# A change to a kernel

A Trainium2 kernel in raw Bass. Each change is traced through the code before it is run; then its result is given, and at the end why.

## The inputs

From the reference program:

~~~python
kernel_name = 'mk_seq_postln_d1_jaxref_r4_1a4246'
~~~

The reference program's inputs, by name, type and shape:

~~~text
L0_attn_hidden_states: float32 [16, 512, 256]
L0_attn_Wq: float32 [256, 256]
L0_attn_Wk: float32 [256, 256]
L0_attn_Wv: float32 [256, 256]
L0_attn_Wb: float32 [4, 256]
L0_attn_qconv_w: float32 [256, 4]
L0_attn_kconv_w: float32 [256, 4]
L0_attn_vconv_w: float32 [256, 4]
L0_attn_fir_short_w: float32 [4, 64, 3]
L0_attn_fir_long_w: float32 [4, 64, 63]
L0_attn_gate_w1: float32 [512, 288]
L0_attn_gate_b1: float32 [512]
L0_attn_gate_w2: float32 [16, 512]
L0_attn_log_temp: float32 [4]
L0_attn_base_bias: float32 [4, 4]
L0_attn_floor_raw: float32 [4, 4]
L0_attn_onorm_w: float32 [64]
L0_attn_Wo: float32 [256, 256]
L0_ffn_router_w: float32 [256, 8]
L0_ffn_router_b: float32 [8]
L0_ffn_we_gate: float32 [8, 256, 256]
L0_ffn_we_up: float32 [8, 256, 256]
L0_ffn_we_down: float32 [8, 256, 256]
~~~

## The kernel

This version passes the check below. Parts that the changes do not touch are left out, as marked.

~~~python
from contextlib import ExitStack
import concourse.bass as bass
from concourse import mybir
F32 = mybir.dt.float32
F32R = mybir.dt.float32r
BF16 = mybir.dt.bfloat16
U32 = mybir.dt.uint32
I32 = mybir.dt.int32
ALU = mybir.AluOpType
ACT = mybir.ActivationFunctionType
AX = mybir.AxisListType
P = 128
BATCH, SEQ, D = 16, 512, 256
HEADS, DH = 4, 64
TOKENS = BATCH * SEQ
TILES = TOKENS // P
TPB = SEQ // P
CH = D // P
PAIRS = BATCH // 2
PT = 2 * TPB
# ... lines 21 to 26 left out
def need(eng, sem, value):
    if isinstance(value, int) and value <= 0:
        return
    eng.wait_ge(sem, value)
# ... lines 31 to 33 left out
        eng.nop(nofuse=True)
# ... lines 35 to 41 left out
def conv_and_fir(nc, t):
    G = BATCH * CH
    HALF = P // 2
    TB, RV, NF, XB, LAG = 8, 4, 3, 4, 4
# ... lines 46 to 53 left out
        def sem(name):
            sems.append(nc.alloc_semaphore(name="A_" + name))
            return sems[-1]
# ... lines 57 to 59 left out
        v_tok = sb("v_tok", [P, 2, TPB, D])
# ... lines 61 to 74 left out
        conv = part(2 * SEQ).rearrange("p (u n) -> p u n", u=2)
# ... lines 76 to 171 left out
                def project(n):
                    s, m = n // CH, n % CH
                    pe.wait_ge(x_in[s % XB], 16 * (s // XB + 1))
                    need(pe, taps, 3 * (n - 1))
                    for c in range(CH):
                        mm = nc.tensor.matmul(ps_x[n % 2][:], wv[:, c, m * P:(m + 1) * P],
                                              x_t[:, s % XB, c, :], start=c == 0, stop=c == CH - 1)
                    mm.then_inc(projected, 1)
# ... lines 180 to 324 left out
LANE = 32
PATHS = 4
HID_CH = GATE_HID // P
BLK = 32
# ... lines 329 to 339 left out
def delta_and_gate(nc, t, keep):
    with ExitStack() as ctx:
# ... lines 342 to 345 left out
        def sem(name):
            return ctx.enter_context(nc.semaphore("B_" + name))
# ... lines 348 to 355 left out
        before = sb("before", [P, P], BF16); ones = sb("ones", [P, P], BF16)
# ... lines 357 to 359 left out
        conv = sb("conv", [P, 2, SEQ]); sq = sb("sq", [P, 2, SEQ])
        kraw = sb("kraw", [P, CH, PTOK]); k_t = sb("k_t", [P, CH, PTOK]); q_t = sb("q_t", [P, CH, PTOK])
        k_tok = sb("k_tok", [P, PT, D])
# ... lines 363 to 365 left out
        a_sb, at_t = area[:, 0], area[:, 1]
        mt = area[:, 2].rearrange("p t h s -> p (t h) s")
        z = sb("z", [P, BLK, BLK]); zt = sb("zt", [P, BLK, BLK])
        xf = sb("xf", [P, UNITS, 2 * BLK])
        s_bd = sb("s_bd", [P, 4, P])
        r_sb = sb("r_sb", [P, 2, HEADS, DH]); u_sb = sb("u_sb", [P, 2, HEADS, DH])
        v_tok = sb("v_tok", [P, PT, D]); delta = sb("delta", [P, PT, D])
# ... lines 373 to 375 left out
        bnst = sb("bn", [P, PT, PATHS, HEADS, 6]); dm = sb("dm", [P, PT, STATS // 2]); gst = sb("gst", [P, PT, 3, STATS])
        st_t = sb("st_t", [3 * STATS, SEQ], F32R)
        lg = sb("lg", [P, UNITS, PATHS]); s32 = sb("s32", [P, UNITS]); r32 = sb("r32", [P, UNITS])
        o_t = sb("o_t", [P, 2, CH, SEQ])
        lbn = sb("lbn", [P, PT, 6]); mv = sb("mv", [P, PT, 2]); rstd = sb("rstd", [P, PT]); shift = sb("shift", [P, PT])
        rl = sb("rl", [P, PT, NEXP]); mx8 = sb("mx8", [P, PT, 8]); mi8 = sb("mi8", [P, PT, 8], U32)
        ef = sb("ef", [P, PT * TOPK]); oh = sb("oh", [P, PT * TOPK, NEXP])
# ... lines 383 to 389 stand in the diff
        squares = sq[:].rearrange("p c (a b) -> p (c a) b", b=D)
        z2 = hid[:].rearrange("p c (a b) -> p (c a) b", b=2 * BLK)
        X = [ps("x0"), ps("x1")]
        B2, B3, B4, B5, SM, TR = (ps(n) for n in ("b2", "b3", "b4", "b5", "small", "turn"))
        w_in = sem("weights_in"); pool_c = sem("pool_const"); dve_c = sem("dve_const"); act_c = sem("act_const")
        xa_in, xg_in = sem("xa_in"), sem("xg_in")
        v_in = sem("v_in")
        sl_in = [sem(f"short_long_in{i}") for i in range(2)]; x_in = [sem(f"x_in{i}") for i in range(2)]
# ... lines 398 to 400 left out
        rooted, rn_ok = sem("norm_rooted"), sem("norm_ok")
        k_turned, k_kept, k_back, kt_kept = sem("k_turned"), sem("k_kept"), sem("k_back"), sem("kt_kept")
        a_mm, a_kept, at_mm, at_kept = sem("a_mm"), sem("a_kept"), sem("at_mm"), sem("at_kept")
        at_masked = sem("at_masked")
# ... lines 405 to 412 stand in the diff
        raw_mm, raw_kept = sem("raw_logits"), sem("raw_logits_kept")
        sm_dve, sm_exp = sem("softmax_dve"), sem("softmax_exp")
        mixp, mix = sem("mix_pool"), [sem(f"mix_dve{i}") for i in range(2)]
        sq_ok, rms_rt = sem("rms_squared"), sem("rms_rooted")
        o_turned, o_kept, wo_mm = sem("o_turned"), sem("o_kept"), sem("wo_mm")
        ln, ln_rt, x1_ok = sem("ln_dve"), sem("ln_rooted"), sem("x1_normed")
        x1_turned, x1_kept, rt_mm = sem("x1_turned"), sem("x1_kept"), sem("router_mm")
        rt, ranked, carried = sem("route_dve"), sem("ranked"), sem("carried")
# ... lines 421 to 425 left out
        POOL_C = 14 + 4 + 6
        SOLVE = 2 * (BLK - 2)
        LN, RT, ST = 8, 13, 10
        tails = (TR, B3)
# ... lines 430 to 432 left out
        with nc.Block() as block:
            @block.sync
            def _(sp):
# ... lines 436 to 448 left out
                def load_xa(p):
                    hold(sp, beta_mm, p)
                    hold(sp, projected, 8 * p)
                    sp.dma_start(xa[:], xd[:, :, bass.ds(p * PTOK, PTOK)]).then_inc(xa_in, 16)
# ... lines 453 to 468 left out
                def load_xg(i, b):
                    hold(sp, gate_mm, 4 * (2 * i + b))
                    sp.dma_start(xg[:], xd[:, :, bass.ds(i * PTOK + b * SEQ, SEQ)]).then_inc(xg_in, 16)
# ... lines 472 to 501 left out
                load_xa(0)
# ... lines 503 to 521 stand in the diff
                    if has_next:
                        load_paths(i + 1)
                step(0, False, True, True)
                with sp.Fori(1, PAIRS - 2) as i:
# ... lines 526 to 535 left out
            def _(pool):
# ... lines 537 to 552 left out
                pool.affine_select(out=before[:], in_=before[:], compare_op=ALU.is_gt, fill=0.0, base=0,
                                   pattern=[[1, P]], channel_multiplier=-1).then_inc(pool_c, 1)
                for h, (op, base, mul) in enumerate(((ALU.is_gt, DH, -1), (ALU.is_ge, -DH, 1))):
                    for g in range(4):
                        one = headsel[:, g, 2 * g + h:2 * g + h + 1]
# ... lines 558 to 567 stand in the diff
                    pool.affine_select(out=z[:], in_=z[:], compare_op=ALU.is_gt, fill=0.0, base=0,
                                       pattern=[[1, BLK], [-1, BLK]], channel_multiplier=0).then_inc(masked, 1)
                    pool.wait_ge(masked, 2 * p + 1)
                    pool.nop(nofuse=True)
                    pool.affine_select(out=z[:], in_=z[:], compare_op=ALU.not_equal, fill=1.0, base=0,
# ... lines 573 to 578 stand in the diff
                                       pattern=[[0, UNITS], [1, P]], channel_multiplier=-1).then_inc(at_masked, 1)
                def mix_pool(i, b):
                    half = 2 * i + b
                    p3 = lambda k: lg[:, 16 * b:16 * b + 16, k:k + 1].to_broadcast([P, 16, DH])
# ... lines 583 to 588 left out
                    pool.wait_ge(mixp, 3 * half + 2)
                    pool.tensor_tensor(sh[:, b], sh[:, b], tmp[:], ALU.add).then_inc(mixp, 1)
                def scatter(i):
                    pool.wait_ge(rt, RT * (i + 1))
                    pool.nop(nofuse=True)
# ... lines 594 to 612 stand in the diff
                step(PAIRS - 1, True, False)
                pool.wait_ge(scattered, 16 * PT * TOPK * (PAIRS - 1))
            @block.tensor
# ... lines 616 to 622 stand in the diff
# ... lines 623 to 634 left out
                def select(p, g):
                    pe.wait_ge(squared, 8 * p + g + 1)
                    for j in range(TPB):
                        i = mm(SM[j * LANE:(j + 1) * LANE, 0:P], headsel[:, g % 4, :], sq[:, g % 2, j * P:(j + 1) * P],
                               start=g % 4 == 0, stop=g % 4 == 3, skip_group_check=True)
                    i.then_inc(selected, 1)
                def turn_norms(p, kq):
                    hold(pe, rooted, 2 * p + kq + 1)
# ... lines 643 to 648 stand in the diff
                                i = mm(SM[j * LANE:(j + 1) * LANE, (2 + b) * P:(3 + b) * P], wb[:, c, :],
                                       xa[:, c, b * SEQ + j * P:b * SEQ + (j + 1) * P], start=c == 0, stop=c == CH - 1,
                                       skip_group_check=True)
                    i.then_inc(beta_mm, 1)
                def turn_betas(p):
                    pe.wait_ge(beta_th, p + 1)
                    for b in range(2):
                        i = nc.tensor.transpose(SM[:, (2 + b) * P:(3 + b) * P], th[:, b * P:(b + 1) * P], ident[:])
                    i.then_inc(beta_turned, 1)
# ... lines 658 to 672 left out
                def at_products(p, jj):
                    for c in range(4):
                        s = slice((2 * jj + c // 2) * P, (2 * jj + c // 2 + 1) * P)
                        for par in range(2):
                            i = mm(quad[2 * (jj % 2) + par][:, c * P:(c + 1) * P], k_t[hp(par), c % 2, s],
                                   q_t[hp(par), c % 2, s], start=True, stop=True)
# ... lines 679 to 685 stand in the diff
                    turn_k(p, 1)
                    turn_norms(p, 0)
                    project(p, 5)
# ... lines 689 to 716 left out
                    for jj in range(4):
                        if jj < 2:
                            pe.wait_ge(a_kept, 8 * p + 6 + 2 * jj)
# ... lines 720 to 726 stand in the diff
                    pe.wait_ge(x_back, 128 * (i + 1))
# ... lines 728 to 764 left out
                    for n_, bank in enumerate((B4, B5, B2, B3)):
                        for u in range(8 * n_, 8 * n_ + 8):
                            w = mm(bank[0:64, (u % 8) * 64:(u % 8 + 1) * 64], xf[0:64, u, :], z2[0:64, u, :],
                                   start=True, stop=True)
# ... lines 769 to 830 stand in the diff
# ... lines 831 to 855 left out
                def turn_logits(i, b, has_prev, has_next):
# ... lines 857 to 859 left out
                    if has_prev and b == 0:
                        pe.wait_ge(rt, RT * (i - 1) + 8)
                    hold(pe, raw_kept, half + 1)
                    for j in range(TPB):
                        o = 128 + (b * TPB + j) * 16
# ... lines 865 to 871 stand in the diff
                            if b:
                                pe.wait_ge(o_kept, 4 * i + m + 1)
                            for j in range(TPB):
                                w = nc.tensor.transpose(tails[m][:, j * P:(j + 1) * P], lo[:, b, j, m * P:(m + 1) * P], ident[:])
                            w.then_inc(o_turned, 1)
                def project_out(i, b):
# ... lines 878 to 908 left out
                def rank(i):
# ... lines 910 to 912 left out
                    mm(SM[:, at:end], before[:], m_bf[:].rearrange("p t e -> p (t e)"), start=True, stop=False,
                       skip_group_check=True)
                    for j in range(PT - 1):
                        mm(SM[:, at + NEXP * (j + 1):end].rearrange("p (t e) -> p t e", e=NEXP), ones[:],
                           m_bf[:, j:j + 1, :].to_broadcast([P, PT - 1 - j, NEXP]), start=False, stop=False,
                           skip_group_check=True)
# ... lines 919 to 936 stand in the diff
# ... lines 937 to 940 left out
                    for b in range(2):
# ... lines 942 to 954 stand in the diff
# ... lines 955 to 960 left out
            def _(act):
# ... lines 962 to 969 left out
                def group_a(p, g):
                    gg = g % 4
# ... lines 972 to 977 stand in the diff
                    b, m = gg // CH, gg % CH
                    dst = (kraw if g < 4 else q_t)[:, m, b * SEQ:(b + 1) * SEQ]
# ... lines 980 to 987 stand in the diff
                    need(act, selected, 8 * p + g - 1)
                    A(sq[:, g % 2], dst, ACT.Square).then_inc(squared, 1)
                def root_squares(p, kq):
                    act.wait_ge(selected, 8 * p + 4 * kq + 4)
                    if kq:
                        act.wait_ge(norms_turned, 2 * p + 1)
                    else:
                        need(act, norms_turned, 2 * p)
                    A(nr[:], SM[:, 0:P], ACT.Sqrt, bias=eps6[:, 0:1]).then_inc(rooted, 1)
                def keep_routes(i):
# ... lines 998 to 1000 left out
                    A(route[:], TR[:, 0:2 * P], ACT.Copy).then_inc(rt_kept, 1)
                def tanh(p):
                    act.wait_ge(beta_mm, p + 1)
                    need(act, beta_turned, p)
# ... lines 1005 to 1012 stand in the diff
                        A(k_t[:, j % CH, (j // CH) * SEQ:(j // CH + 1) * SEQ], (B5, B4)[j % 2][:], ACT.Copy).then_inc(kt_kept, 1)
                    group_b(p, 4)
# ... lines 1015 to 1028 left out
                def merge(i, k):
# ... lines 1030 to 1048 left out
                    else:
# ... lines 1050 to 1071 stand in the diff
                    half = 2 * i + b
                    act.wait_ge(st_turned, half + 1)
                    need(act, gate_mm, 4 * half)
                    A(st_t[:], TR[0:3 * STATS, :], ACT.Copy).then_inc(st_kept, 1)
# ... lines 1076 to 1081 left out
                def rms(i, b):
# ... lines 1083 to 1086 left out
                    A(squares, lo[:, b], ACT.Square).then_inc(sq_ok, 1)
# ... lines 1088 to 1096 stand in the diff
                    rms(i, 0)
                    if has_next:
                        merge(i + 1, 3)
# ... lines 1100 to 1111 stand in the diff
                def apply_norm(i):
# ... lines 1113 to 1117 left out
                def keep_x1(i, b):
                    act.wait_ge(wo_mm, 4 * (i + 1))
# ... lines 1120 to 1134 stand in the diff
                    else:
# ... lines 1136 to 1146 stand in the diff
                    keep_x1(PAIRS - 1, b)
                keep_routes(PAIRS - 1)
            @block.vector
            def _(dve):
# ... lines 1151 to 1161 left out
                V.tensor_scalar(floor16[:], floor16[:], 0.05, None, ALU.mult).then_inc(dve_c, 1)
                V.tensor_scalar(itemp[:], itemp[:], 1e-4, None, ALU.add).then_inc(dve_c, 1)
                dve.wait_ge(dve_c, 7)
                V.reciprocal(itemp[:], itemp[:]).then_inc(dve_c, 1)
# ... lines 1166 to 1172 stand in the diff
                    gg = g % 4
                    dve.wait_ge(tap3, 8 * p + g + 1)
                    for k in range(1, TAPS):
                        need(dve, taps, 24 * p + 3 * g + k - 1)
                        V.scalar_tensor_tensor(conv[:, g % 2, k:], X[g % 2][:, :SEQ - k],
                                               cw[:, g // 4, gg % CH, 3 - k:4 - k], conv[:, g % 2, k:],
                                               ALU.mult, ALU.add).then_inc(taps, 1)
# ... lines 1180 to 1192 left out
                def stage1b(p, last=None, first=False):
# ... lines 1194 to 1198 left out
                    tanh = SM[:, 2 * P:4 * P].rearrange("p (t r) -> p t r", r=LANE)[:, :, 0:HEADS]
                    V.tensor_scalar(beta[:], tanh, 0.5, 0.5, ALU.mult, ALU.add).then_inc(beta_ok, 1)
# ... lines 1201 to 1207 stand in the diff
                        jj, par = n_ // 2, n_ % 2
                        ts = slice(2 * jj, 2 * jj + 2)
# ... lines 1210 to 1264 left out
                def bn(s, k):
                    for b in range(2):
                        n_ = b * TPB + s
                        src = (sh[:, b, s], lo[:, b, s], v_tok[:, n_], delta[:, n_])[k]
                        for h in range(HEADS):
                            w = V.bn_stats(bnst[:, n_, (0, 1, 3, 2)[k], h, :], src[:, h * DH:(h + 1) * DH])
                    return w
                def recur(i, has_prev, has_next):
                    vv = v_tok[:].rearrange("p (b t) c -> p b t c", t=TPB)
# ... lines 1274 to 1335 stand in the diff
                    c = ST * i
                    dve.wait_ge(st_dve, c + 1)
                    need(dve, st_turned, 2 * i)
                    V.tensor_tensor(g[:, :, :, 0], f[:, :, :, 1], f[:, :, :, 4], ALU.add).then_inc(st_dve, 1)
                    V.tensor_tensor(dm[:], f[:, :, :, 1], f[:, :, :, 4], ALU.subtract).then_inc(st_dve, 1)
# ... lines 1341 to 1400 left out
                def scale_mix(i, b):
                    r = r32[:, 16 * b:16 * b + 16]
                    dve.wait_ge(rms_rt, 2 * i + b + 1)
                    V.reciprocal(r, s32[:, 16 * b:16 * b + 16]).then_inc(mix[b], 1)
# ... lines 1405 to 1413 stand in the diff
                    weigh(i, 1)
# ... lines 1415 to 1422 left out
                    scale_mix(i, 0)
# ... lines 1424 to 1429 stand in the diff
                    dve.wait_ge(x_in[b], 16 * (i + 1))
                    for j in range(2):
                        dve.wait_ge(wo_mm, 4 * i + 2 * b + j + 1)
                        V.tensor_tensor(x1[:, b, 2 * j:2 * j + 2, 0:D], x1[:, b, 2 * j:2 * j + 2, 0:D],
                                        tails[j][:].rearrange("p (t c) -> p t c", c=D), ALU.add).then_inc(ln, 1)
                def row_stats(i, b):
# ... lines 1436 to 1444 left out
                def scale_norm(i):
                    dve.wait_ge(ln_rt, i + 1)
                    V.reciprocal(rstd[:], rstd[:]).then_inc(ln, 1)
                    dve.wait_ge(ln, LN * i + 7)
                    V.scalar_tensor_tensor(shift[:], mv[:, :, 0], -1.0, rstd[:], ALU.mult, ALU.mult).then_inc(ln, 1)
# ... lines 1450 to 1480 left out
                def place(i):
# ... lines 1482 to 1488 left out
                    dve.wait_ge(rt, c + 9)
                    V.tensor_reduce(slot_f[:], oh[:], AX.X, ALU.add).then_inc(rt, 1)
                    dve.wait_ge(rt, c + 10)
                    dve.nop(nofuse=True)
                    V.tensor_copy(slot_u[:], slot_f[:]).then_inc(rt, 1)
# ... lines 1494 to 1506 stand in the diff
                        solver(i + 1)
                    else:
# ... lines 1509 to 1519 stand in the diff
                    row_stats(end, b)
                scale_norm(end)
# ... lines 1522 to 1533 left out
        def sem(name):
            return ctx.enter_context(nc.semaphore("C_" + name))
# ... lines 1536 to 1565 left out
        w_in, pool_c, idx, counted = keep["experts_in"], sem("pool_const"), sem("tables"), sem("counted")
# ... lines 1567 to 1742 left out
                def step(j, u):
                    if not isinstance(j, int) or j + 1 < NMOE:
                        keep_x(j + 1, 1 - u)
                    if not isinstance(j, int) or j > 1:
                        keep_a(j - 2, u)
                    silu(j, u)
                    if not isinstance(j, int) or j > 1:
                        keep_y(j - 2, u)
# ... lines 1751 to 1870 left out
                def step(j, k):
                    if not isinstance(j, int) or j + 1 < NMOE:
                        low_x(j + 1, (k + 1) % 2)
                    if not isinstance(j, int) or j > 1:
                        low_a(j - 2, k % 2)
                    gated(j, k % 2)
                    place(j - 1, (k + 3) % 4)
# ... lines 1878 to 1921 left out
def post_norm_layer(nc, t):
# ... lines 1923 to 1930 left out
    with ExitStack() as ctx:
# ... lines 1932 to 1936 left out
        keep = {
            "area": area, "wgu": wgu, "wg": wgu[:, :, :, 0:D], "wu": wgu[:, :, :, D:GU], "wd": wd,
            "experts_in": ctx.enter_context(nc.semaphore("experts_in")),
# ... lines 1940 to 1979 left out
~~~

## The check

Each version is built for the chip and then run in the instruction-level simulator with its race detector on. The run must end, and the outputs must be finite and agree with the reference within bounds. A version can fail by a data race, a semaphore race, a deadlock, NaN or inf, wrong values, a read of memory that it has not written, or a refusal by the build. The simulator fills memory that was never written with NaN and refuses most reads of bytes that still belong to an earlier tile.

## Change 1, to the kernel above

~~~diff
--- before.py
+++ after.py
@@ -383,7 +383,7 @@
         m_bf = sb("m_bf", [P, PT, NEXP], BF16); m_sum = sb("m_sum", [P, NEXP])
         tok2 = sb("tok2", [P, PT]); slot_f = sb("slot_f", [P, PT * TOPK])
         rk = sb("rk", [P, PT, NEXP])
-        z1 = conv[:].rearrange("p c (a b) -> p (c a) b", b=BLK)
+        z1 = z
         tmp = kraw[:, 0, :].rearrange("p (t c) -> p t c", c=D)
         raw_logits = conv
         w1_in = hid[0:3 * STATS, 0, 0:GATE_HID]
@@ -405,8 +405,8 @@
         a_out, z_in, masked, solve, zt_ok = sem("a_out"), sem("z_in"), sem("z_masked"), sem("solve"), sem("zt_ok")
         x_out, xt_out, x_back = sem("x_out"), sem("xt_out"), sem("x_back")
         m_pe, m_dve, m_act = sem("merge_pe"), sem("merge_dve"), sem("merge_act")
-        s_zero, r_p, r_q, r_r1, r_r, r_u, r_ub = (sem(n) for n in (
-            "s_zero", "rec_p", "rec_q", "rec_r1", "rec_r", "rec_u", "rec_ub"))
+        r_p, r_q, r_r1, r_r, r_u, r_ub = (sem(n) for n in (
+            "rec_p", "rec_q", "rec_r1", "rec_r", "rec_u", "rec_ub"))
         r_sx, r_s, r_o, r_out = sem("rec_sx"), sem("rec_s"), sem("rec_o"), sem("rec_out")
         st_dve, st_turned, st_kept = sem("stats_dve"), sem("stats_turned"), sem("stats_kept")
         gate_mm, gelu_ok, logit_mm = sem("gate_mm"), sem("gelu_ok"), sem("logit_mm")
@@ -503,19 +503,19 @@
                 load_v(0)
                 load_paths(0)
                 solve_dmas(0)
+                load_xa(1)
                 solved_dmas(0)
-                load_xa(1)
                 def step(i, has_prev, has_next, has_after):
                     load_xg(i, 0)
                     if has_prev:
                         store_x1(i - 1)
                     if has_next:
                         solve_dmas(i + 1)
-                    load_xg(i, 1)
-                    if has_next:
-                        solved_dmas(i + 1)
                     if has_after:
                         load_xa(i + 2)
+                    load_xg(i, 1)
+                    if has_next:
+                        solved_dmas(i + 1)
                     if has_next:
                         load_v(i + 1)
                     load_x1(i)
@@ -558,10 +558,6 @@
                         pool.affine_select(out=one, in_=one, compare_op=op, fill=0.0, base=base, pattern=[[0, 1]],
                                            channel_multiplier=mul).then_inc(pool_c, 1)
                 pool.memset(m_acc[:], 0.0).then_inc(pool_c, 1)
-                def zero_state(p):
-                    need(pool, r_q, 4 * p)
-                    pool.nop(nofuse=True)
-                    pool.memset(s_bd[:], 0.0).then_inc(s_zero, 1)
                 def mask_blocks(p):
                     pool.wait_ge(z_in, 64 * (p + 1))
                     pool.nop(nofuse=True)
@@ -573,6 +569,7 @@
                                        pattern=[[1, BLK], [-1, BLK]], channel_multiplier=0).then_inc(masked, 1)
                 def mask_at(p):
                     pool.wait_ge(at_kept, 8 * (p + 1))
+                    pool.wait_ge(x_back, 128 * (p + 1))
                     pool.nop(nofuse=True)
                     flat = at_t.rearrange("p t h s -> p (t h) s")
                     pool.affine_select(out=flat, in_=flat, compare_op=ALU.is_ge, fill=0.0, base=0,
@@ -594,19 +591,19 @@
                     dispatch(pool, t, x1, slot_u, scattered)
                 pool.memset(mt[:], 0.0).then_inc(pool_c, 1)
                 pool.memset(xf[:], 0.0).then_inc(pool_c, 1)
-                zero_state(0)
-                pool.wait_ge(pool_c, POOL_C + 2)
+                pool.memset(s_bd[:], 0.0).then_inc(pool_c, 1)
+                pool.wait_ge(pool_c, POOL_C + 3)
                 mask_blocks(0)
                 mask_at(0)
                 def step(i, has_prev, has_next):
                     if has_next:
-                        zero_state(i + 1)
                         mask_blocks(i + 1)
-                        mask_at(i + 1)
                     if has_prev:
                         scatter(i - 1)
-                    for b in range(2):
-                        mix_pool(i, b)
+                    mix_pool(i, 0)
+                    if has_next:
+                        mask_at(i + 1)
+                    mix_pool(i, 1)
                 step(0, False, True)
                 with pool.Fori(1, PAIRS - 1) as i:
                     step(i, True, True)
@@ -616,7 +613,7 @@
             def _(pe):
                 mm = nc.tensor.matmul
                 pe.wait_ge(w_in, 16 * 19)
-                pe.wait_ge(pool_c, POOL_C + 2)
+                pe.wait_ge(pool_c, POOL_C + 3)
                 pe.wait_ge(dve_c, 10)
                 def project(p, g):
                     gg = g % 4
@@ -643,6 +640,9 @@
                     nc.tensor.transpose(SM[:, P:2 * P], nr[:], ident[:]).then_inc(norms_turned, 1)
                 def betas(p):
                     need(pe, beta_ok, 2 * p)
+                    need(pe, rn_ok, 2 * p)
+                    if not isinstance(p, int) or p > 1:
+                        pe.wait_ge(sm_dve, 11 * (p - 2) + 1)
                     for b in range(2):
                         for c in range(CH):
                             for j in range(TPB):
@@ -679,7 +679,6 @@
                             if c == 3:
                                 i.then_inc(at_mm, 1)
                 def stage1b(p, last=None):
-                    select(p, 3)
                     if last is not None:
                         pe.wait_ge(x1_kept, 4 * (last + 1))
                     turn_k(p, 0)
@@ -720,7 +719,8 @@
                         else:
                             pe.wait_ge(at_kept, 8 * p + 2 * (jj - 1))
                         at_products(p, jj)
-                    turn_norms(p, 1)
+                        if jj == 1:
+                            turn_norms(p, 1)
                     if last is not None:
                         rank(last)
                 def merges(i):
@@ -769,62 +769,69 @@
                         w.then_inc(m_pe, 1)
                     pe.wait_ge(m_dve, 9 * (i + 1))
                     pe.wait_ge(m_act, 9 * (i + 1))
+                def solve_rows(i, s):
+                    pe.wait_ge(r_r, 4 * i + s + 1)
+                    for c in range(8):
+                        b, h = c // 4, c % 4
+                        w = mm(B2[:, c * DH:(c + 1) * DH], mt[:, (b * TPB + s) * HEADS + h, :], r_sb[:, b, h, :],
+                               start=True, stop=True)
+                    w.then_inc(r_u, 1)
+                def from_state(i, s):
+                    pe.wait_ge(r_s, 6 * i + 2 * s)
+                    for c in range(4):
+                        b, m = c // 2, c % 2
+                        tl = slice((b * TPB + s) * P, (b * TPB + s + 1) * P)
+                        w = mm(B2[:, c * P:(c + 1) * P], k_t[:, m, tl], s_bd[:, c, :], start=True, stop=True)
+                    w.then_inc(r_p, 1)
+                    pe.wait_ge(r_out, 4 * i + s)
+                    for c in range(4):
+                        b, m = c // 2, c % 2
+                        tl = slice((b * TPB + s) * P, (b * TPB + s + 1) * P)
+                        w = mm(B4[:, c * P:(c + 1) * P], q_t[:, m, tl], s_bd[:, c, :], start=c == 0, stop=False,
+                               skip_group_check=True)
+                    w.then_inc(r_q, 1)
+                def to_state(i, s):
+                    pe.wait_ge(r_ub, 4 * i + s + 1)
+                    for c in range(4):
+                        b, m = c // 2, c % 2
+                        w = mm(B5[:, c * P:(c + 1) * P], k_tok[:, b * TPB + s, m * P:(m + 1) * P],
+                               u_sb[:, b, 2 * m:2 * m + 2, :], start=True, stop=True)
+                    w.then_inc(r_sx, 1)
+                def within(i, s):
+                    pe.wait_ge(r_ub, 4 * i + s + 1)
+                    if s == 0:
+                        pe.wait_ge(at_masked, i + 1)
+                    for c in range(8):
+                        b, h = c // 4, c % 4
+                        w = mm(B4[:, c * DH:(c + 1) * DH], at_t[:, b * TPB + s, h, :], u_sb[:, b, h, :],
+                               start=s == 0 and c == 0, stop=c == 7, skip_group_check=True)
+                    w.then_inc(r_o, 1)
                 def recur(i, has_prev, has_next):
-                    pe.wait_ge(s_zero, i + 1)
-                    for s in range(TPB):
-                        if s:
-                            pe.wait_ge(r_s, 6 * i + 2 * s)
-                        for c in range(4):
-                            b, m = c // 2, c % 2
-                            tl = slice((b * TPB + s) * P, (b * TPB + s + 1) * P)
-                            w = mm(B2[:, c * P:(c + 1) * P], k_t[:, m, tl], s_bd[:, c, :], start=True, stop=True)
-                        w.then_inc(r_p, 1)
-                        if s:
-                            pe.wait_ge(r_out, 4 * i + s)
-                        for c in range(4):
-                            b, m = c // 2, c % 2
-                            tl = slice((b * TPB + s) * P, (b * TPB + s + 1) * P)
-                            w = mm(B4[:, c * P:(c + 1) * P], q_t[:, m, tl], s_bd[:, c, :], start=c == 0, stop=False,
-                                   skip_group_check=True)
-                        w.then_inc(r_q, 1)
+                    if has_next:
+                        turn_betas(i + 1)
+                    to_state(i, 0)
+                    if has_next:
+                        project(i + 1, 1)
+                    within(i, 0)
+                    if has_prev:
+                        project_out(i - 1, 0)
+                        project_out(i - 1, 1)
+                    for s in range(1, TPB):
+                        from_state(i, s)
                         if has_next:
-                            project(i + 1, s)
-                            if s == 0:
-                                betas(i + 1)
-                            if s == 1:
-                                turn_betas(i + 1)
-                            if s:
-                                select(i + 1, s - 1)
-                        if has_prev and s == 0:
-                            project_out(i - 1, 0)
+                            project(i + 1, s + 1)
                         if has_prev and s == 3:
                             turn_x1(i - 1, 0)
-                        pe.wait_ge(r_r, 4 * i + s + 1)
-                        for c in range(8):
-                            b, h = c // 4, c % 4
-                            w = mm(B2[:, c * DH:(c + 1) * DH], mt[:, (b * TPB + s) * HEADS + h, :], r_sb[:, b, h, :],
-                                   start=True, stop=True)
-                        w.then_inc(r_u, 1)
+                        solve_rows(i, s)
+                        if has_next:
+                            select(i + 1, s - 1)
+                        if s < TPB - 1:
+                            to_state(i, s)
+                        elif has_next:
+                            select(i + 1, 3)
                         if has_prev and s == 3:
                             turn_x1(i - 1, 1)
-                        if has_next and s == 3:
-                            project(i + 1, 4)
-                        if s == 0:
-                            pe.wait_ge(at_masked, i + 1)
-                        pe.wait_ge(r_ub, 4 * i + s + 1)
-                        if s < TPB - 1:
-                            for c in range(4):
-                                b, m = c // 2, c % 2
-                                w = mm(B5[:, c * P:(c + 1) * P], k_tok[:, b * TPB + s, m * P:(m + 1) * P],
-                                       u_sb[:, b, 2 * m:2 * m + 2, :], start=True, stop=True)
-                            w.then_inc(r_sx, 1)
-                        for c in range(8):
-                            b, h = c // 4, c % 4
-                            w = mm(B4[:, c * DH:(c + 1) * DH], at_t[:, b * TPB + s, h, :], u_sb[:, b, h, :],
-                                   start=False, stop=c == 7, skip_group_check=True)
-                        w.then_inc(r_o, 1)
-                        if has_prev and s == 0:
-                            project_out(i - 1, 1)
+                        within(i, s)
                 def gate(i, b, has_next):
                     half = 2 * i + b
                     pe.wait_ge(st_dve, ST * (i + 1))
@@ -865,7 +872,6 @@
                         w = mm(SM[:, o:o + 16], raw_logits[:, b, j * P:(j + 1) * P], sel[:], start=True, stop=True)
                     w.then_inc(logit_mm, 1)
                 def turn_mix(i):
-                    need(pe, rt, RT * i)
                     for b in range(2):
                         pe.wait_ge(mix[b], 7 * (i + 1))
                         for m in range(CH):
@@ -919,18 +925,23 @@
                     mm(SM[:, at:end].rearrange("p (t e) -> p t e", e=NEXP), ones[:],
                        m_acc[:].unsqueeze(1).to_broadcast([P, PT, NEXP]), start=False, stop=True,
                        skip_group_check=True).then_inc(ranked, 1)
-                for g in range(4):
+                project(0, 0)
+                betas(0)
+                turn_betas(0)
+                for g in range(1, 5):
                     project(0, g)
-                    if g == 0:
-                        betas(0)
-                    if g == 1:
-                        turn_betas(0)
-                    if g:
-                        select(0, g - 1)
-                project(0, 4)
+                    if g > 1:
+                        select(0, g - 2)
+                select(0, 3)
                 stage1b(0)
-                merges(0)
                 def step(i, has_prev, has_next):
+                    if has_next:
+                        project(i + 1, 0)
+                        betas(i + 1)
+                    merges(i)
+                    solve_rows(i, 0)
+                    if has_prev:
+                        turn_mix(i - 1)
                     recur(i, has_prev, has_next)
                     if has_next:
                         stage1b(i + 1, i - 1 if has_prev else None)
@@ -942,13 +953,11 @@
                         gate(i, b, has_next)
                     for b in range(2):
                         turn_logits(i, b, has_prev, has_next)
-                    if has_next:
-                        merges(i + 1)
-                    turn_mix(i)
                 step(0, False, True)
                 with pe.Fori(1, PAIRS - 1) as i:
                     step(i, True, True)
                 step(PAIRS - 1, True, False)
+                turn_mix(PAIRS - 1)
                 end = PAIRS - 1
                 for b in range(2):
                     project_out(end, b)
@@ -972,6 +981,8 @@
                     act.wait_ge(projected, 8 * p + g + 1)
                     need(act, raw, 8 * p + g - 1)
                     need(act, squared, 8 * p + g - 1)
+                    if g == 0:
+                        need(act, logit_mm, 2 * (p - 1))
                     A(conv[:, g % 2], X[g % 2][:], ACT.Copy, scale=cw[:, g // 4, gg % CH, 3:4]).then_inc(tap3, 1)
                 def group_b(p, g):
                     gg = g % 4
@@ -980,8 +991,9 @@
                     act.wait_ge(taps, 24 * p + 3 * (g + 1))
                     if g == 0:
                         need(act, k_turned, 4 * p)
+                        need(act, mixp, 6 * (p - 1))
                     if g == 4:
-                        need(act, r_q, 4 * p)
+                        need(act, r_q, 3 * p)
                         need(act, at_mm, 8 * p)
                     A(dst, conv[:, g % 2], ACT.Silu).then_inc(raw, 1)
                     act.wait_ge(raw, 8 * p + g + 1)
@@ -1005,8 +1017,6 @@
                     need(act, rt_turned, p - 2)
                     A(th[:], SM[:, 2 * P:4 * P], ACT.Tanh, scale=0.5).then_inc(beta_th, 1)
                 def stage1b(p, last=None):
-                    root_squares(p, 0)
-                    group_a(p, 4)
                     group_a(p, 5)
                     for j in range(4):
                         act.wait_ge(k_back, 4 * p + j + 1)
@@ -1050,22 +1060,38 @@
                         cp(mt[0:64, 8:16, 64:128], c2(B5[0:64, :]))
                         act.wait_ge(m_pe, 14 * i + 14)
                         cp(mt[0:64, 24:32, 64:128], c2(B3[0:64, :]))
+                def keep_u(i, s):
+                    act.wait_ge(r_u, 4 * i + s + 1)
+                    A(u_sb[:].rearrange("p b h d -> p (b h d)"), B2[:], ACT.Copy).then_inc(r_ub, 1)
+                def keep_o(i):
+                    for k in range(4):
+                        b, m = k // 2, k % 2
+                        act.wait_ge(o_turned, 4 * i + k + 1)
+                        if k == 0:
+                            need(act, rt_mm, i)
+                        A(o_t[:, b, m, :], tails[m][:], ACT.Copy).then_inc(o_kept, 1)
                 def recur(i, has_prev, has_next):
-                    for s in range(TPB):
+                    if has_next:
+                        tanh(i + 1)
+                    keep_u(i, 0)
+                    if has_prev:
+                        keep_o(i - 1)
+                    if has_next:
+                        group_a(i + 1, 1)
+                        group_b(i + 1, 0)
+                    for s in range(1, TPB):
                         if has_next:
-                            group_a(i + 1, s)
-                        if has_next and s == 0:
-                            tanh(i + 1)
+                            group_a(i + 1, s + 1)
+                            group_b(i + 1, s)
                         if has_prev and s == 2:
                             root_norm(i - 1)
                         if has_prev and s == 3:
                             keep_x1(i - 1, 0)
-                        act.wait_ge(r_u, 4 * i + s + 1)
-                        A(u_sb[:].rearrange("p b h d -> p (b h d)"), B2[:], ACT.Copy).then_inc(r_ub, 1)
-                        if has_next:
-                            group_b(i + 1, s)
+                        keep_u(i, s)
                         if has_prev and s == 2:
                             apply_norm(i - 1)
+                        if has_next and s == 3:
+                            root_squares(i + 1, 0)
                         if has_prev and s == 3:
                             keep_x1(i - 1, 1)
                 def gate(i, b):
@@ -1088,9 +1114,11 @@
                     act.wait_ge(mix[b], 7 * i + 5)
                     A(s32[:, 16 * b:16 * b + 16], s32[:, 16 * b:16 * b + 16], ACT.Sqrt, bias=eps5[:, 0:1],
                       scale=1.0 / DH).then_inc(rms_rt, 1)
-                def merge_and_mix(i, has_next):
+                def merge_and_mix(i, has_next, has_after):
                     act.wait_ge(sm_dve, 11 * i + 4)
                     A(lg[:], lg[:], ACT.Exp).then_inc(sm_exp, 1)
+                    if has_after:
+                        group_a(i + 2, 0)
                     if has_next:
                         for k in range(3):
                             merge(i + 1, k)
@@ -1100,12 +1128,6 @@
                     rms(i, 1)
                     if has_next:
                         merge(i + 1, 4)
-                    for k in range(4):
-                        b, m = k // 2, k % 2
-                        act.wait_ge(o_turned, 4 * i + k + 1)
-                        if k == 0:
-                            need(act, rt_mm, i)
-                        A(o_t[:, b, m, :], tails[m][:], ACT.Copy).then_inc(o_kept, 1)
                 def root_norm(i):
                     act.wait_ge(ln, LN * i + 6)
                     A(rstd[:], mv[:, :, 1], ACT.Sqrt, bias=eps5[:, 0:1]).then_inc(ln_rt, 1)
@@ -1120,15 +1142,17 @@
                     for m in range(CH):
                         act.wait_ge(x1_turned, 4 * i + 2 * b + m + 1)
                         A(o_t[:, b, m, :], tails[m][:], ACT.Copy).then_inc(x1_kept, 1)
+                group_a(0, 0)
+                tanh(0)
                 for g in range(4):
-                    group_a(0, g)
-                    if g == 0:
-                        tanh(0)
+                    group_a(0, g + 1)
                     group_b(0, g)
+                root_squares(0, 0)
                 stage1b(0)
+                group_a(1, 0)
                 for k in range(5):
                     merge(0, k)
-                def step(i, has_prev, has_next):
+                def step(i, has_prev, has_next, has_after):
                     recur(i, has_prev, has_next)
                     if has_next:
                         stage1b(i + 1, i - 1 if has_prev else None)
@@ -1136,11 +1160,13 @@
                         keep_routes(i - 1)
                     for b in range(2):
                         gate(i, b)
-                    merge_and_mix(i, has_next)
-                step(0, False, True)
-                with act.Fori(1, PAIRS - 1) as i:
-                    step(i, True, True)
-                step(PAIRS - 1, True, False)
+                    merge_and_mix(i, has_next, has_after)
+                step(0, False, True, True)
+                with act.Fori(1, PAIRS - 2) as i:
+                    step(i, True, True, True)
+                step(PAIRS - 2, True, True, False)
+                step(PAIRS - 1, True, False, False)
+                keep_o(PAIRS - 1)
                 root_norm(PAIRS - 1)
                 apply_norm(PAIRS - 1)
                 for b in range(2):
@@ -1166,7 +1192,7 @@
                 dve.wait_ge(w1_high, 1)
                 low = slice(2 * STATS, 3 * STATS)
                 V.tensor_tensor(w1s[low, :], w1_in[low], w1s[low, :], ALU.subtract).then_inc(dve_c, 1)
-                dve.wait_ge(pool_c, POOL_C + 2)
+                dve.wait_ge(pool_c, POOL_C + 3)
                 V.tensor_reduce(sel[:], ident[:].rearrange("p (c k) -> p k c", k=LANE)[:, 0:16, :], AX.X,
                                 ALU.add).then_inc(dve_c, 1)
                 def taps_of(p, g):
@@ -1201,7 +1227,6 @@
                     V.tensor_scalar(nbeta[:], tanh, -0.5, -0.5, ALU.mult, ALU.add).then_inc(beta_ok, 1)
                     keep_k(p, 2)
                     keep_k(p, 3)
-                    taps_of(p, 4)
                     taps_of(p, 5)
                     dve.wait_ge(beta_ok, 2 * (p + 1))
                     for n_ in range(PT):
@@ -1274,62 +1299,77 @@
                     bb = beta[:].rearrange("p (b t) h -> p b t h", t=TPB)
                     qn = rn[:, 1].rearrange("p (b t h) -> p b t h", t=TPB, h=HEADS)
                     dl = delta[:].rearrange("p (b t) c -> p b t c", t=TPB)
-                    dve.wait_ge(v_in, 16 * (i + 1))
                     dve.wait_ge(rn_ok, 2 * (i + 1))
-                    for s in range(TPB):
-                        dve.wait_ge(r_p, 4 * i + s + 1)
+                    def residual(s):
+                        dve.wait_ge(r_p, 3 * i + s)
                         V.tensor_tensor(r_sb[:].rearrange("p b h d -> p b (h d)"), vv[:, :, s, :],
                                         B2[:].rearrange("p (b c) -> p b c", b=2), ALU.subtract).then_inc(r_r1, 1)
-                        dve.wait_ge(r_r1, 4 * i + s + 1)
+                        dve.wait_ge(r_r1, 3 * i + s)
                         V.tensor_tensor(r_sb[:], r_sb[:], bb[:, :, s, :].unsqueeze(3).to_broadcast([P, 2, HEADS, DH]),
                                         ALU.mult).then_inc(r_r, 1)
-                        if has_next:
-                            taps_of(i + 1, s)
-                        if s == 0:
-                            if has_prev:
-                                add_out(i - 1, 0)
-                                row_stats(i - 1, 0)
-                            for q in range(TPB):
-                                bn(q, 2)
-                        if s == 1 and has_prev:
-                            add_out(i - 1, 1)
-                            row_stats(i - 1, 1)
-                        if s == 2:
-                            if has_prev:
-                                scale_norm(i - 1)
-                            bn(0, 1)
-                            dve.wait_ge(r_out, 4 * i + 2)
-                            bn(1, 3)
-                        if s == 3:
-                            bn(1, 1)
-                            dve.wait_ge(r_out, 4 * i + 3)
-                            bn(2, 3)
-                            for q in (2, 3):
-                                bn(q, 0)
-                                bn(q, 1)
-                        if s < TPB - 1:
-                            dve.wait_ge(r_sx, 3 * i + s + 1)
-                            dve.wait_ge(r_q, 4 * i + s + 1)
-                            for q in range(2):
-                                hs = slice(q * DH, (q + 1) * DH)
-                                V.tensor_tensor(s_bd[hs, :, hs], s_bd[hs, :, hs],
-                                                B5[hs, :].rearrange("p (c d) -> p c d", d=P)[:, :, hs],
-                                                ALU.add).then_inc(r_s, 1)
-                        if s == 1:
-                            for b in range(2):
-                                dve.wait_ge(sl_in[b], 16 * (1 + 2 * HEADS) * (i + 1))
-                            bn(0, 0)
-                        if s == 2:
-                            bn(1, 0)
+                    def state(s):
+                        dve.wait_ge(r_sx, 3 * i + s + 1)
+                        if s:
+                            dve.wait_ge(r_q, 3 * i + s)
+                        for q in range(2):
+                            hs = slice(q * DH, (q + 1) * DH)
+                            new = B5[hs, :].rearrange("p (c d) -> p c d", d=P)[:, :, hs]
+                            if s:
+                                w = V.tensor_tensor(s_bd[hs, :, hs], s_bd[hs, :, hs], new, ALU.add)
+                            else:
+                                w = V.tensor_copy(s_bd[hs, :, hs], new)
+                            w.then_inc(r_s, 1)
+                    def output(s):
                         dve.wait_ge(r_o, 4 * i + s + 1)
                         V.tensor_tensor(dl[:, :, s, :].rearrange("p b (h d) -> p b h d", d=DH),
                                         B4[:].rearrange("p (b h d) -> p b h d", h=HEADS, d=DH),
                                         qn[:, :, s, :].unsqueeze(3).to_broadcast([P, 2, HEADS, DH]),
                                         ALU.mult).then_inc(r_out, 1)
-                        if s == 0 or s == 3:
-                            dve.wait_ge(r_out, 4 * i + s + 1)
-                            w = bn(s, 3)
-                    w.then_inc(st_dve, 1)
+                    for q in range(TPB):
+                        bn(q, 2)
+                    state(0)
+                    if has_next:
+                        taps_of(i + 1, 1)
+                    output(0)
+                    if has_prev:
+                        add_out(i - 1, 0)
+                        row_stats(i - 1, 0)
+                    dve.wait_ge(r_out, 4 * i + 1)
+                    bn(0, 3)
+                    residual(1)
+                    if has_next:
+                        taps_of(i + 1, 2)
+                    if has_prev:
+                        add_out(i - 1, 1)
+                        row_stats(i - 1, 1)
+                    state(1)
+                    for b in range(2):
+                        dve.wait_ge(sl_in[b], 16 * (1 + 2 * HEADS) * (i + 1))
+                    bn(0, 0)
+                    output(1)
+                    residual(2)
+                    if has_next:
+                        taps_of(i + 1, 3)
+                    if has_prev:
+                        scale_norm(i - 1)
+                    bn(0, 1)
+                    dve.wait_ge(r_out, 4 * i + 2)
+                    bn(1, 3)
+                    state(2)
+                    bn(1, 0)
+                    output(2)
+                    residual(3)
+                    if has_next:
+                        taps_of(i + 1, 4)
+                    bn(1, 1)
+                    dve.wait_ge(r_out, 4 * i + 3)
+                    bn(2, 3)
+                    for q in (2, 3):
+                        bn(q, 0)
+                        bn(q, 1)
+                    output(3)
+                    dve.wait_ge(r_out, 4 * i + 4)
+                    bn(3, 3).then_inc(st_dve, 1)
                 def stats(i):
                     f = bnst[:].rearrange("p t k h s -> p t (k h) s")
                     g = gst[:, :, 1].rearrange("p t (a s) -> p t a s", s=2)
@@ -1405,9 +1445,17 @@
                     dve.wait_ge(mix[b], 7 * i + 6)
                     V.tensor_tensor(v3(lo[:, b]), v3(lo[:, b]), r.unsqueeze(2).to_broadcast([P, 16, DH]),
                                     ALU.mult).then_inc(mix[b], 1)
-                def merge_and_mix(i, has_next):
+                def first_rows(i):
+                    bb = beta[:].rearrange("p (b t) h -> p b t h", t=TPB)
+                    vv = v_tok[:].rearrange("p (b t) (h d) -> p b t h d", t=TPB, d=DH)
+                    dve.wait_ge(v_in, 16 * (i + 1))
+                    V.tensor_tensor(r_sb[:], vv[:, :, 0], bb[:, :, 0, :].unsqueeze(3).to_broadcast([P, 2, HEADS, DH]),
+                                    ALU.mult).then_inc(r_r, 1)
+                def merge_and_mix(i, has_next, has_after):
                     softmax(i)
                     weigh(i, 0)
+                    if has_after:
+                        taps_of(i + 2, 0)
                     if has_next:
                         merge(i + 1, 0)
                     add_two(i, 0)
@@ -1424,6 +1472,7 @@
                     add_pool(i, 1)
                     sum_squares(i, 1)
                     if has_next:
+                        first_rows(i + 1)
                         merge(i + 1, 4)
                     scale_mix(i, 1)
                 def add_out(i, b):
@@ -1494,13 +1543,15 @@
                     V.tensor_reduce(m_sum[:], m_bf[:].rearrange("p t e -> p e t"), AX.X, ALU.add).then_inc(rt, 1)
                     dve.wait_ge(rt, c + 12)
                     V.tensor_tensor(m_acc[:], m_acc[:], m_sum[:], ALU.add).then_inc(rt, 1)
-                for g in range(4):
+                for g in range(5):
                     taps_of(0, g)
                 stage1b(0, first=True)
                 solver(0)
+                taps_of(1, 0)
+                first_rows(0)
                 for k in range(5):
                     merge(0, k)
-                def step(i, has_prev, has_next):
+                def step(i, has_prev, has_next, has_after):
                     recur(i, has_prev, has_next)
                     if has_next:
                         stage1b(i + 1, i - 1 if has_prev else None)
@@ -1509,11 +1560,12 @@
                         choose(i - 1)
                         stats(i)
                         place(i - 1)
-                    merge_and_mix(i, has_next)
-                step(0, False, True)
-                with dve.Fori(1, PAIRS - 1) as i:
-                    step(i, True, True)
-                step(PAIRS - 1, True, False)
+                    merge_and_mix(i, has_next, has_after)
+                step(0, False, True, True)
+                with dve.Fori(1, PAIRS - 2) as i:
+                    step(i, True, True, True)
+                step(PAIRS - 2, True, True, False)
+                step(PAIRS - 1, True, False, False)
                 end = PAIRS - 1
                 for b in range(2):
                     add_out(end, b)
~~~

### Trace

1. Hunks in order.
 - `z1` moves from a view of `conv` to `z`, both 32 by 32 fp32 per partition.
 - Semaphore `s_zero` goes.
 - SP: `load_xa(1)` and `load_xa(i + 2)` move ahead of the `solved_dmas` calls.
 - Pool: `zero_state` goes, one `s_bd` memset makes `pool_c` POOL_C + 3, and `mask_at` gains an `x_back` wait and a new place.
 - PE: the `pool_c` wait is raised, `betas` gains waits, and `select(p, 3)` and `turn_norms(p, 1)` move. `recur` is split, with r_p and r_q falling to 3 per pair. `turn_mix` moves a step later and loses its `rt` wait.
 - ACT: `group_a` and `group_b` gain waits on `logit_mm` and `mixp`, `r_q` becomes 3p, and `keep_o` moves.
 - DVE: `first_rows`, `residual`, `state` and `output` appear; taps run one group earlier.

2. Does dropping the per-pair zero leave stale state? `state(0)` uses `V.tensor_copy(s_bd[hs, :, hs], new)`, overwriting both diagonal blocks. Off-diagonal blocks keep the single Pool zero, which PE and DVE await through `POOL_C + 3`. Block 0 of a pair no longer reads state: `first_rows` forms v times beta, equal to (v - 0) times beta. The copy cannot overtake the old `from_state(i-1, 3)`, because it waits `r_sx` 3i+1 from a later matmul, and the Trainium skill (TensorE) says matmuls complete in program order. Closed.

3. Does B4 start correctly without the q product at s = 0? `start=s == 0 and c == 0` clears the bank's bits over all four quadrants. Chunks 1 to 7 write disjoint 64-column ranges, so they overwrite on clear bits, as the Trainium skill (PSUM) states. For s = 1, `from_state` starts at c = 0, its other chunks overwrite, and `within` adds. Closed.

4. Counts. r_r: one from `first_rows`, three from `residual`, so `4 * i + s + 1` holds. r_p and r_q: 3i+s after s = 1, 2, 3. For i = 0, s = 1 the residual waits 1; for i = 1, s = 1 it waits 4; for i = 7, s = 3 it waits 24, all reached. r_s gains 2 at each of s = 0, 1, 2, so `6 * i + 2 * s` is exact. r_sx stays 3 per pair; r_u, r_ub, r_o and r_out stay 4. `need(act, r_q, 3 * p)` matches.

5. Recurrence reuse. B2 at `from_state(i, 1)`: the copy out of it is covered by r_ub 4i+1, waited in `to_state(i, 0)`. B2 at `solve_rows`: r_r follows the residual's read. B5 at `to_state(i, 1)`: r_s 6i+2 was waited. B4 at `from_state`: `r_out` 4i+s. `u_sb` is rewritten only after r_u, which follows `within(i, s-1)` in PE order. `r_sb` in `first_rows(i+1)` follows DVE's wait for r_o 4i+4. These close.

6. SM holds accumulating `select` groups, tanh, norms and logits. Could `betas(i+1)` disturb them from its earlier place? It waits `beta_ok` and `rn_ok` at 2p and `sm_dve` at 11(p-2)+1, the readers of the previous contents. For p = 1 no logits exist and the guard skips. `turn_betas` precedes `select(i+1, 0)`, and between selects 0 and 3 only projections, recurrence banks and tails are written. No clear falls inside the group.

7. `taps_of(p, 4)` now precedes DVE's tanh read of SM. Can `select(p, 4)` write SM during that read? It needs `squared` 8p+5 from `group_b(p, 4)`, which follows ACT's wait for `k_back` 4p+4. That needs `keep_k(p, 3)`, issued after both tanh reads. Closed by that chain. `root_squares(p, 0)` reads after select 3, and PE next touches SM after `rooted`.

8. `conv` now carries group 0 of pair i+2 through the merges. `group_a(i+2, 0)` waits `logit_mm` 2(i+1), the last turn of `raw_logits` at step i. `z1` no longer lies there. Is `z` free? The next load of `z` follows A of pair i+1, made by PE after `merges(i)`, which ends on `m_dve` and `m_act` 9(i+1). The hold inside `solve_dmas` and the solver's uses of `z` are left out; the input dependence on A supports the order. PE's `merges` starts on x_back 128(i+1).

9. `kraw` aliases the Pool's `tmp`. `group_b(i+1, 0)` waits mixp 6i, every Pool mix through pair i-1. Pool's mix of pair i depends on softmax(i), which DVE runs after stage1b(i+1), so no overlap opens.

10. Delayed `turn_mix(i-1)`: the removed `rt` wait covered DVE's `place(i-2)`. `mix[b]` at 7i comes later on DVE than that `place`, and its chained waits cover it. TR and B3 are free after the merge waits at the end of `merges(i)`. `lo` is reloaded in `load_paths`, whose hold is left out; if it waits on `o_turned`, SP waits into PE's step i, whose inputs `xa`, `v` and `x_back` were issued earlier in SP's order. No cycle there.

11. Middle trip for deadlock, i = 3. PE: project(4,0), betas, merges(3), solve_rows(3,0), turn_mix(2), turn_betas(4). ACT had group_a(4,0) before merge(3,k), matching PE; DVE has taps(4,0) before merge(3,0). Then tanh, keep_u(0), keep_o(2), group_a(4,1), group_b(4,0). PE gives to_state, project 1, within, project_out 0 and 1. DVE's add_out(2,0) precedes residual(1), so project_out(2,1) can proceed before from_state(3,1). At s = 3, group_b(4,3) needs `selected` 8p+2, given at s = 2; select 3 needs its square, issued before keep_u(3,3). No cycle.

12. Ends. Prologue: project(0, 0..4) meets taps 0..4, and group_b(0, 3) needs `selected` 2, reached. `load_xa(1)` needs projected 8, reached in stage1b(0). Last: ACT at i = 5 does group_a(7, 0), at i = 6 none; PE does project(7, 0) in step 6. The tail runs `turn_mix(7)` and `keep_o(7)` before the end's projections and norm.

13. `first_rows(i+1)` waits `v_in` before `scale_mix(i, 1)`. If `load_v` held on the final `mix[1]` of pair i, it would hang; that line is left out and decides nothing. SP issues `load_v(i+1)` after `solved_dmas(i+1)`, whose solver has already run. `mask_at(i+1)` awaiting `x_back` delays mix_pool(i, 1), but solver(i+1) does not need that mix. The place of `root_squares(p, 1)` against PE's `turn_norms` at jj = 1 is also left out.

14. No printed line yields a fault. The riskiest access is the early group 0 in `conv`, closed by `need(act, logit_mm, 2 * (p - 1))`; next is `s_bd` reuse, closed by `r_sx`. The residual doubt lies in unseen holds around `load_v` and the second norm root. The forecast is a pass.

Verdict before the run: it passes the check (chance of passing: 75 in 100).

### Result

The version passed the check.

## Why change 1 passed

A near version failed with a data race:

~~~text
PsumBankConflict: PSUM bank conflict (core 0): PE WRITE(B_ps_small) and the earlier DVE READ(B_ps_small) both use PSUM bank 6, partitions 0-31, and nothing orders them: the earlier instruction is DVE instruction #251 and engine PE is only synchronized with DVE instructions through #250.
Prior Instruction I-6577 : DVE Reciprocal wait:S[B_norms_turned]>=2 out=[dt.float32@B_rn_set+32:[[64, 128], [4, 4], [16, 2], [1, 4]]] in=[dt.float32@B_ps_small_set+128:[[512, 128], [32, 4], [1, 8]]]  update:S[B_norm_ok]++1
[cut]
~~~

From that version to this one:

~~~diff
--- before.py
+++ after.py
@@ -641,4 +641,5 @@
                 def betas(p):
                     need(pe, beta_ok, 2 * p)
+                    need(pe, rn_ok, 2 * p)
                     if not isinstance(p, int) or p > 1:
                         pe.wait_ge(sm_dve, 11 * (p - 2) + 1)
@@ -1077,13 +1078,12 @@
                         keep_o(i - 1)
                     if has_next:
+                        group_a(i + 1, 1)
                         group_b(i + 1, 0)
                     for s in range(1, TPB):
                         if has_next:
-                            group_a(i + 1, s)
+                            group_a(i + 1, s + 1)
                             group_b(i + 1, s)
                         if has_prev and s == 2:
                             root_norm(i - 1)
-                        if has_next and s == 3:
-                            group_a(i + 1, 4)
                         if has_prev and s == 3:
                             keep_x1(i - 1, 0)
~~~

The easiest place to break was bank SM (`ps_small`). Change 1 moves `betas(i + 1)` from inside `recur` to before `merges(i)`. In the old order the PE had already passed `pe.wait_ge(m_dve, 9 * (i + 1))`. Those DVE merges are issued after `stage1b`, so that wait also covered the norm reads.

In the new order only `project(1, 0)` stands between `stage1b(0)` and `betas(1)`. `beta_ok` 2 covers DVE's reads only up to the tanh reads, and the `sm_dve` wait is skipped for p = 1. What is left is `need(pe, rn_ok, 2 * p)`, here 2.

The near version lacks that line. It also issues ACT's `group_a` calls in another order, but the message concerns only the PE and DVE. The message names the DVE Reciprocal that waits `B_norms_turned` >= 2, reads `B_ps_small` and increments `B_norm_ok`. This is pair 0's second norm read, and the PE was synchronized one DVE instruction short, at #250. The PE instruction is cut from the message, but it is likely a matmul of `betas(1)`.

For p > 1 the wait `sm_dve` 11(p-2)+1 lies in `softmax(p - 2)`, which DVE issues after `stage1b(p - 1)`, so it likely covers the same read.

The rule comes from the message, and the Trainium skill's PSUM page agrees: two engines on one bank and quadrant must be ordered, whatever the address.

The trace in hindsight. The forecast was right. Step 6 decided it: it names `rn_ok` at 2p as ordering the earlier SM readers and notes that the guard skips p = 1. It does not say that `rn_ok` is then the only wait covering the second norm read. Step 14 ranks `conv` and `s_bd` as the riskiest instead.

Steps 8, 10 and 13 leaned on left-out holds around `z`, `lo`, `load_v` and the second norm root. The pass settles these for the simulator; it settles nothing about the chip.

To carry over. When a PE write to a shared PSUM bank moves ahead of a block of waits, list each earlier reader of that bank and find the wait that now covers it, first for the trip where a guard skips one.
